# A change to a kernel

A Trainium2 kernel in Tile for eight cores. Each change is traced through the code before it is run; then its result is given, and at the end why.

## The inputs

From the reference program:

~~~python
kernel_name = 'mk_seq_postln_d1_jaxref_r4_468aad'
~~~

The reference program's inputs, by name, type and shape, before any split over the cores:

~~~text
L0_attn_x: bfloat16 [2, 1024, 512]
L0_attn_Wq: bfloat16 [512, 512]
L0_attn_bq: bfloat16 [512]
L0_attn_Bq: bfloat16 [16, 512]
L0_attn_Aq: bfloat16 [512, 16]
L0_attn_Wk: bfloat16 [512, 512]
L0_attn_bk: bfloat16 [512]
L0_attn_Bk: bfloat16 [16, 512]
L0_attn_Ak: bfloat16 [512, 16]
L0_attn_Wv: bfloat16 [512, 512]
L0_attn_bv: bfloat16 [512]
L0_attn_Bv: bfloat16 [16, 512]
L0_attn_Av: bfloat16 [512, 16]
L0_attn_Wo: bfloat16 [512, 512]
L0_attn_bo: bfloat16 [512]
L0_attn_Bo: bfloat16 [16, 512]
L0_attn_Ao: bfloat16 [512, 16]
L0_ffn_Wg: bfloat16 [512, 8]
L0_ffn_W1: bfloat16 [8, 512, 704]
L0_ffn_W3: bfloat16 [8, 512, 704]
L0_ffn_W2: bfloat16 [8, 704, 512]
L0_ffn_sw1: bfloat16 [512, 704]
L0_ffn_sw3: bfloat16 [512, 704]
L0_ffn_sw2: bfloat16 [704, 512]
~~~

## The kernel

This version passes the check below.

~~~python
import concourse.bass as bass
import concourse.tile as tile
from concourse import mybir
from concourse.masks import make_identity
dt = mybir.dt
BF, F32, F32R, U32, I32 = dt.bfloat16, dt.float32, dt.float32r, dt.uint32, dt.int32
AF = mybir.ActivationFunctionType
ALU = mybir.AluOpType
AX = mybir.AxisListType
GROUPS = [list(range(8))]
H = 704
NH = 6
SCALE = 32 ** -0.5
def input_shard_spec():
    r = ("core_a", "core_b", "hbm")
    spec = {}
    for n in "qkv":
        spec["L0_attn_W" + n] = (r, None)
        spec["L0_attn_A" + n] = (r, None)
        spec["L0_attn_b" + n] = (r,)
    for n in ("W1", "W3", "W2"):
        spec["L0_ffn_" + n] = (r, None, None)
    return spec
def kernel(tc, ins, outs):
    nc = tc.nc
    A = lambda n: ins["L0_attn_" + n]
    Fm = lambda n: ins["L0_ffn_" + n]
    out = outs[0]
    f32 = lambda ap: ap.bitcast(F32)
    pid_sp = nc.sync.partition_id()
    pid_dve = nc.vector.partition_id()
    oe_dram = nc.dram_tensor("oe_all", [8 * 256, 512], BF)
    PE = mybir.EngineType.PE
    with tc.sbuf_pool(name="c", bufs=1) as cp, tc.sbuf_pool(name="w", bufs=2) as wp, \
            tc.sbuf_pool(name="pp", bufs=6) as ppool, \
            tc.psum_pool(name="psA", bufs=2) as psA, tc.psum_pool(name="psB", bufs=3) as psB, \
            tc.psum_pool(name="psC", bufs=1) as psC:
        def big(nm):
            return psA.tile([128, 1024], F32, name=nm, tag="big")
        def stt(nm, d=F32):
            return psB.tile([128, 512 if d == F32 else 1024], d, name=nm, tag="st")
        def misc(nm, d=F32):
            return stt(nm, d)
        def accp(nm, d=F32):
            return psC.tile([128, 512 if d == F32 else 1024], d, name=nm, tag="acc")
        def evac(eng, o, i):
            (nc.vector.tensor_copy if eng == "v" else nc.scalar.copy)(o, i)
        def mm(o, l, r, start, stop):
            nc.tensor.matmul(o, l, r, start=start, stop=stop, skip_group_check=True)
        ct = lambda sh, d, nm, tag=None: cp.tile(sh, d, name=nm, tag=tag or nm)
        xrow = ct([128, 8, 512], BF, "xrow")
        xown = [ct([128, 512], BF, f"xown{b}") for b in range(2)]
        WQV, WK = ct([128, 512], BF, "WQV"), ct([64, 512], BF, "WK")
        AQV, AK = ct([128, 32], BF, "AQV"), ct([64, 16], BF, "AK")
        BQV, BK = ct([32, 512], BF, "BQV"), ct([16, 512], BF, "BK")
        bQV, bK = ct([128, 1], BF, "bQV"), ct([64, 1], BF, "bK")
        WO, AO, BO = ct([128, 4, 512], BF, "WO"), ct([128, 4, 16], BF, "AO"), ct([16, 512], BF, "BO")
        bo, bocol = ct([1, 512], BF, "bo"), ct([128, 4], BF, "bocol")
        Wg = ct([128, 4, 8], BF, "Wg")
        w13 = {n: ct([128, 4, H], BF, n) for n in ("W1", "W3", "sw1", "sw3")}
        w2 = {n: ct([128, NH, 512], BF, n) for n in ("W2", "sw2")}
        ident = ct([128, 128], BF, "ident")
        warm = ct([128, 512], BF, "warm")
        ms = tc.manual_schedule(engines={PE, mybir.EngineType.Activation, mybir.EngineType.SP})
        ms.__enter__()
        nc.vector.memset(warm[:], 0.0)
        make_identity(nc, ident[:])
        nc.vector.memset(AQV[:], 0.0)
        xv = A("x").rearrange("b (t p) d -> b p t d", p=128)
        def ldx(i, n=2):
            nc.sync.dma_start(xrow[:, i * n:(i + 1) * n, :], xv[0, :, i * n:(i + 1) * n, :])
        ldx(0)
        nc.scalar.dma_start(WK[:], A("Wk")[:, :])
        nc.scalar.dma_start(BK[:], A("Bk")[:, :])
        ldx(1)
        nc.scalar.dma_start(WQV[0:64, :], A("Wq")[:, :])
        ldx(2)
        nc.scalar.dma_start(WQV[64:128, :], A("Wv")[:, :])
        ldx(3)
        with nc.allow_non_contiguous_dma(reason="small"):
            nc.gpsimd.dma_start(AK[:], A("Ak")[:, :])
            nc.gpsimd.dma_start(bK[:], A("bk").rearrange("(p o) -> p o", o=1))
            nc.gpsimd.dma_start(AQV[0:64, 0:16], A("Aq")[:, :])
            nc.gpsimd.dma_start(AQV[64:128, 16:32], A("Av")[:, :])
            nc.gpsimd.dma_start(bQV[0:64, :], A("bq").rearrange("(p o) -> p o", o=1))
            nc.gpsimd.dma_start(bQV[64:128, :], A("bv").rearrange("(p o) -> p o", o=1))
            nc.scalar.dma_start(BQV[0:16, :], A("Bq")[:, :])
            nc.scalar.dma_start(BQV[16:32, :], A("Bv")[:, :])
            nc.sync.dma_start(xown[1][:], A("x")[1, bass.ds(pid_sp * 128, 128), :])
            nc.sync.dma_start(WO[:], A("Wo").rearrange("(o p) d -> p o d", p=128))
            nc.sync.dma_start(AO[:], A("Ao").rearrange("(o p) r -> p o r", p=128))
            nc.sync.dma_start(BO[:], A("Bo")[:, :])
            nc.sync.dma_start(Wg[:], Fm("Wg").rearrange("(c p) e -> p c e", p=128))
            nc.sync.dma_start(bo[:], A("bo").rearrange("(o d) -> o d", o=1))
            nc.sync.dma_start(bocol[:], A("bo").rearrange("(c p) -> p c", p=128))
            nc.sync.dma_start(xown[0][:], A("x")[0, bass.ds(pid_sp * 128, 128), :])
        def load13(n):
            src = Fm(n)
            src = src[0] if len(src.shape) == 3 else src
            for c in range(4):
                nc.sync.dma_start(w13[n][:, c, :], src[c * 128:(c + 1) * 128, :])
        def load2(n):
            src = Fm(n)
            src = src[0] if len(src.shape) == 3 else src
            for c in range(5):
                nc.sync.dma_start(w2[n][:, c, :], src[c * 128:(c + 1) * 128, :])
            nc.sync.dma_start(w2[n][0:64, 5, :], src[640:704, :])
        perm, permk = ct([128, 128], BF, "perm"), ct([64, 128], BF, "permk")
        selv, identr = ct([128, 64], F32R, "selv"), ct([128, 128], F32R, "identr")
        onecol = ct([128, 1], F32, "onecol")
        triu, ones = ct([128, 128], BF, "triu"), ct([128, 128], BF, "ones")
        iota, iota8, mhalf = ct([128, 256], BF, "iota"), ct([128, 8], F32, "iota8"), ct([128, 1], F32, "mhalf")
        nc.vector.memset(permk[:], 0.0)
        nc.vector.tensor_copy(permk[:, 0:32], ident[0:64, 0:32])
        nc.vector.tensor_copy(permk[:, 64:96], ident[0:64, 32:64])
        nc.vector.tensor_copy(perm[:, 0:32], ident[:, 0:32])
        nc.vector.tensor_copy(perm[:, 32:64], ident[:, 64:96])
        nc.vector.tensor_copy(perm[:, 64:96], ident[:, 32:64])
        nc.vector.tensor_copy(perm[:, 96:128], ident[:, 96:128])
        nc.vector.tensor_tensor(onecol[:], ident[:, 32:33], ident[:, 96:97], ALU.add)
        nc.vector.tensor_copy(selv[:, 0:32], ident[:, 32:64])
        nc.vector.tensor_copy(selv[:, 32:64], ident[:, 96:128])
        nc.gpsimd.tensor_copy(identr[:], ident[:])
        def consts2():
            nc.gpsimd.memset(ones[:], 1.0)
            nc.gpsimd.affine_select(out=triu[:], in_=ones[:], compare_op=ALU.is_ge, fill=0.0, base=0,
                                    pattern=[[1, 128]], channel_multiplier=-1)
            nc.gpsimd.iota(iota[:], [[1, 256]], base=0, channel_multiplier=0, allow_small_or_imprecise_dtypes=True)
            nc.gpsimd.iota(iota8[:], [[1, 8]], base=0, channel_multiplier=0, allow_small_or_imprecise_dtypes=True)
            nc.gpsimd.memset(mhalf[:], -0.5)
        atq, atk = ct([32, 128], BF, "atq"), ct([16, 128], BF, "atk")
        bias = ct([128, 2], F32, "bias")
        WTq, WTk = ct([128, 4, 128], F32R, "WTq"), ct([128, 4, 128], F32R, "WTk")
        xT0 = ct([128, 4, 1024], F32R, "xT0")
        xTs = ct([128, 4, 128], F32R, "xTs")
        xoT0 = ct([128, 4, 128], BF, "xoT0")
        xoT1 = ct([128, 4, 128], BF, "xoT1")
        xT1 = ct([128, 8, 4, 128], F32R, "xT1")
        QA = [ct([128, 1024], F32R, f"QA{b}") for b in range(2)]
        KZ = [ct([128, 1024], F32R, f"KZ{b}") for b in range(2)]
        KA = [ct([128, 1024], F32R, f"KA{b}") for b in range(2)]
        KS = [ct([128, 1024], F32R, f"KS{b}") for b in range(2)]
        QS = [ct([128, 1024], F32R, f"QS{b}") for b in range(2)]
        VA = [ct([128, 8, 2, 65], BF, f"VA{b}") for b in range(2)]
        for b in range(2):
            nc.gpsimd.memset(VA[b][:, :, :, 64:65], 1.0)
        def xtrans(t2):
            ps = psB.tile([128, 1024], BF, name="xtp", tag="st")
            v = ps[:].rearrange("p (c t) -> p c t", c=4)
            for tt in range(2):
                for c in range(4):
                    nc.tensor.transpose(v[:, c, tt * 128:(tt + 1) * 128],
                                        xrow[:, t2 * 2 + tt, c * 128:(c + 1) * 128], ident[:])
            evac("v", xT0[:, 0:2, t2 * 256:(t2 + 1) * 256], v[:, 0:2, :])
            evac("s", xT0[:, 2:4, t2 * 256:(t2 + 1) * 256], v[:, 2:4, :])
        wst = {}
        def wprep_a(nm, An, pm, at, R):
            aps = accp("aps")
            mm(aps[0:R, 0:128], An[:], pm[:], True, True)
            nc.vector.tensor_scalar(at[:], aps[0:R, 0:128], 0.5, None, ALU.mult)
        def wprep_w(nm, Wn, pm):
            wst[nm] = wps = big("wps")
            for c in range(4):
                s = slice(c * 128, (c + 1) * 128)
                mm(wps[:, s], Wn[:, s], pm[:], c == 0, False)
        def wprep_l(nm, Bn, at, WT):
            wps = wst[nm]
            for c in range(4):
                s = slice(c * 128, (c + 1) * 128)
                mm(wps[:, s], Bn[:, s], at[:], False, True)
            evac("s", WT[:], wps[:, 0:512].rearrange("p (c o) -> p c o", c=4))
        def dummy(n):
            wps_ = misc("warm")
            for i in range(n):
                mm(wps_[:], warm[:, 0:128], warm[:], True, True)
        def kq(b, hf, WT, dst, bc, eng, ps):
            s = slice(hf * 512, (hf + 1) * 512)
            for c in range(4):
                rhs = xT0[:, c, s] if b == 0 else xT1[:, hf * 4:hf * 4 + 4, c, :]
                mm(ps[:, 0:512], WT[:, c, :], rhs, c == 0, c == 3)
            if eng == "v":
                nc.vector.tensor_scalar(dst[b][:, s], ps[:, 0:512], bias[:, bc:bc + 1], None, ALU.add)
            else:
                nc.scalar.activation(dst[b][:, s], ps[:, 0:512], AF.Identity, bias=bias[:, bc:bc + 1])
        def kswap(b):
            nc.sync.dma_start(f32(KS[b][0:64, :]), f32(KZ[b][64:128, :]))
            nc.sync.dma_start(f32(KS[b][64:128, :]), f32(KZ[b][0:64, :]))
        def qswap(b, hf):
            s = slice(hf * 512, hf * 512 + 512)
            nc.sync.dma_start(f32(QS[b][0:64, s]), f32(QA[b][64:128, s]))
            nc.sync.dma_start(f32(QS[b][64:128, s]), f32(QA[b][0:64, s]))
        def ka(b, hf):
            s = slice(hf * 512, (hf + 1) * 512)
            nc.gpsimd.tensor_scalar(KA[b][:, s], f32(KZ[b][:, s]), onecol[:], None, ALU.add)
        def vprep(b, ps):
            for t in range(8):
                mm(ps[:, t * 64:(t + 1) * 64], QA[b][:, t * 128:(t + 1) * 128], selv[:], True, True)
            v = ps[:].rearrange("p (t h d) -> p t h d", t=8, h=2)
            nc.scalar.copy(VA[b][:, :, :, 0:32], v)
            nc.vector.tensor_tensor(VA[b][:, :, :, 32:64], v, VA[b][:, :, :, 0:32], ALU.subtract)
        def own_trans(b, ps):
            v = ps[:].rearrange("p (c t) -> p c t", c=8)[:, 0:4, :]
            for c in range(4):
                nc.tensor.transpose(v[:, c, :], xown[b][:, c * 128:(c + 1) * 128], ident[:])
            if b:
                nc.vector.tensor_copy(xTs[:], v)
                nc.gpsimd.tensor_copy(xoT1[:], f32(xTs[:]))
            else:
                nc.scalar.copy(xoT0[:], v)
        def ag(dst, src, pat="R p f -> S p R f"):
            with tc.collective(replica_groups=GROUPS, shared_outs=[dst], sems=1) as cc:
                (rs,) = cc.sems
                inc = cc.remote_dma_broadcast_einops(dst, src, remote_sem=rs, repeat=pat)
                cc.wait_inc(rs, inc, acquire=[dst])
        def ag2(b):
            with tc.collective(replica_groups=GROUPS, shared_outs=[XO[b][:], XA[b][:]], sems=2) as cc:
                i0 = cc.remote_dma_broadcast_einops(XO[b][:], oh[b][:], remote_sem=cc.sems[0], repeat="R p f -> S p R f")
                i1 = cc.remote_dma_broadcast_einops(XA[b][:], x1b[b][:], remote_sem=cc.sems[1], repeat="R p f -> S p R f")
                cc.wait_inc(cc.sems[0], i0, acquire=[XO[b][:]])
                cc.wait_inc(cc.sems[1], i1, acquire=[XA[b][:]])
        AT = [ct([128, 8, 64], F32R, f"ATok{b}") for b in range(2)]
        U = [(b, hf, h) for b in range(2) for hf in range(2) for h in range(2)]
        LEAD = 12
        smt, mng, accs_t, Pt, stp = {}, {}, {}, {}, {}
        def sm(s, t=None):
            u, i = divmod(s, 8)
            b, hf, h = U[u]
            qt, kk = divmod(i, 2)
            if i == 0:
                mng[u] = wp.tile([128, 4], F32R, name="mneg")
            if kk == 0:
                smt[u] = big("sm")
            swap = t is not None and U[t // 8][2] == h
            r = slice(64 * (1 - h), 64 * (1 - h) + 64) if swap else slice(64 * h, 64 * h + 64)
            q, k = (QS[b], KS[b]) if swap else (QA[b], KZ[b])
            mm(smt[u][:, kk * 512:(kk + 1) * 512], q[r, bass.ds(hf * 512 + qt, 128, step=4)],
               k[r, kk * 512:(kk + 1) * 512], True, True)
            if kk:
                nc.vector.tensor_reduce(mng[u][:, qt:qt + 1], smt[u][:], AX.X, ALU.max, negate=True)
            if i == 7:
                m = 64 * h + 32
                nc.sync.dma_start(f32(QA[b][m:m + 1, hf * 512:(hf + 1) * 512]), f32(mng[u][:]))
        def st(t):
            u, kt = divmod(t, 8)
            b, hf, h = U[u]
            r = slice(64 * h, 64 * h + 64)
            ps = stt("st")
            mm(ps[:], KA[b][r, kt * 128:(kt + 1) * 128], QA[b][r, hf * 512:(hf + 1) * 512], True, True)
            stp[t] = ps
        def ex_(t):
            Pt[t] = ppool.tile([128, 512], BF, name="P")
            nc.scalar.activation(Pt[t][:], stp[t][:], AF.Exp, scale=SCALE)
        def pv(t):
            if t < 0:
                return
            u, kt = divmod(t, 8)
            b, hf, h = U[u]
            if kt == 0:
                accs_t[u] = psC.tile([128, 4, 65], F32, name="acc", tag="acc")
            acc = accs_t[u]
            for qt in range(4):
                mm(acc[:, qt, :], Pt[t][:, qt * 128:(qt + 1) * 128], VA[b][:, kt, h, :],
                   kt == 0 and qt == 0, kt == 7)
            if kt == 7:
                a = wp.tile([128, 4, 65], F32, name="accs")
                nc.scalar.copy(a[:], acc[:])
                rc = wp.tile([128, 4, 1], F32, name="rc")
                nc.vector.reciprocal(rc[:], a[:, :, 64:65])
                tt = wp.tile([128, 4, 32], F32, name="tsum")
                e = nc.vector if u == 7 else nc.gpsimd
                e.tensor_tensor(tt[:], a[:, :, 0:32], a[:, :, 32:64], ALU.add)
                e.tensor_tensor(AT[b][:, hf * 4:hf * 4 + 4, h * 32:(h + 1) * 32], tt[:],
                                        rc[:].to_broadcast([128, 4, 32]), ALU.mult)
        WoT = ct([128, 4, 512], F32R, "WoT")
        aot = ct([16, 512], BF, "aot")
        aw = ct([16, 2, 8], BF, "aw")
        awf = ct([16, 8], F32, "awf")
        WoG = ct([128, 4, 8], F32R, "WoG")
        cs = ct([128, 8], F32, "cs")
        def prep_aot():
            ap = stt("aop", BF)
            for o in range(4):
                nc.tensor.transpose(ap[0:16, o * 128:(o + 1) * 128], AO[:, o, :], ident[:])
            nc.vector.tensor_scalar(aot[:], ap[0:16, 0:512], 0.5, None, ALU.mult)
        def prep_wo(c, gt=None):
            s = slice(c * 128, (c + 1) * 128)
            ps = (gt or stt)("wops")
            mm(ps[:], BO[:, s], aot[:], True, False)
            for o in range(4):
                mm(ps[:, o * 128:(o + 1) * 128], WO[:, o, s], ident[:], False, o == 3)
            evac("s", WoT[:, c, :], ps[:])
        def prep_g1():
            ps = accp("gps")
            for o in range(4):
                mm(ps[0:16, 0:8], AO[:, o, :], Wg[:, o, :], o == 0, o == 3)
            for o in range(4):
                mm(ps[:, 8:16], ones[:], Wg[:, o, :], o == 0, o == 3)
            nc.vector.tensor_scalar(awf[:], ps[0:16, 0:8], 0.5, None, ALU.mult)
            nc.vector.tensor_copy(cs[:], ps[:, 8:16])
            nc.vector.tensor_copy(aw[:, 0, :], awf[:])
            nc.vector.tensor_tensor(aw[:, 1, :], awf[:], aw[:, 0, :], ALU.subtract)
        def prep_g2(gt):
            ps = gt("gps")
            for c in range(4):
                s = slice(c * 128, (c + 1) * 128)
                o8 = ps[:, c * 8:(c + 1) * 8]
                for o in range(4):
                    mm(o8, WO[:, o, s], Wg[:, o, :], o == 0, False)
                mm(o8, BO[:, s], aw[:, 0, :], False, False)
                mm(o8, BO[:, s], aw[:, 1, :], False, True)
            nc.vector.tensor_copy(WoG[:].rearrange("p c e -> p (c e)"), ps[:, 0:32])
        AR = [ct([128, 8, 64], F32R, f"AR{b}") for b in range(2)]
        XA = [ct([128, 8, 512], BF, f"XA{b}", "xT1" if b else "XA0") for b in range(2)]
        XO = [ct([128, 8, 8], BF, f"XO{b}") for b in range(2)]
        x1 = [ct([128, 512], F32, f"x1_{b}") for b in range(2)]
        x1b = [ct([128, 512], BF, f"x1b_{b}") for b in range(2)]
        oh = [ct([128, 8], BF, f"oh_{b}") for b in range(2)]
        x1Tb = ct([128, 4, 256], BF, "x1Tb")
        ef = ct([128, 2, 1], F32, "ef")
        gate = ct([128, 2, 1], F32, "gate")
        idx8 = [ct([128, 8], U32, f"idx8_{b}") for b in range(2)]
        ATt = [ct([128, 4, 128], F32R, f"ATt{b}") for b in range(2)]
        def a2a(b):
            with tc.collective(replica_groups=GROUPS, shared_outs=[AR[b][:]], sems=1) as cc:
                (rs,) = cc.sems
                inc = cc.remote_dma_broadcast_einops(AR[b][:], AT[b][:], remote_sem=rs, rearrange="R p S f -> S p R f")
                cc.wait_inc(rs, inc, acquire=[AR[b][:]])
        def ln_stats(src, nm):
            st6 = wp.tile([128, 6], F32, name="st6" + nm)
            mv = wp.tile([128, 2], F32, name="mv" + nm)
            nc.vector.bn_stats(st6[:], src)
            nc.vector.bn_aggr(mv[:], st6[:])
            ve = wp.tile([128, 1], F32, name="ve" + nm)
            rs = wp.tile([128, 1], F32, name="rs" + nm)
            nc.vector.tensor_scalar(ve[:], mv[:, 1:2], 1e-5, None, ALU.add)
            nc.gpsimd.tensor_tensor(rs[:], ve[:], mhalf[:], ALU.pow)
            return mv, rs
        def post_t(b, gt):
            atp = gt("atp")
            for c in range(4):
                mm(atp[:, c * 128:(c + 1) * 128], AR[b][:, 2 * c:2 * c + 2, :].rearrange("p a f -> p (a f)"),
                   identr[:], True, True)
            evac("v", ATt[b][:], atp[:].rearrange("p (c o) -> p c o", c=4))
        ypt = {}
        def post_pre(b, gt):
            ypt[b] = gt("yp")
            mm(ypt[b][:], ident[:], xown[b][:], True, False)
            mm(ypt[b][:], ones[0:1, :], bo[:], False, False)
        def post_y(b):
            for c in range(4):
                mm(ypt[b][:], ATt[b][:, c, :], WoT[:, c, :], False, c == 3)
        lgt = {}
        def post_lg(b, gt):
            lgt[b] = lg = gt("lg")
            xoT = xoT1 if b else xoT0
            for c in range(4):
                mm(lg[:, 0:8], xoT[:, c, :], Wg[:, c, :], c == 0, False)
            for c in range(4):
                mm(lg[:, 0:8], bocol[:, c:c + 1].to_broadcast([128, 128]), Wg[:, c, :], False, False)
            for c in range(4):
                mm(lg[:, 0:8], ATt[b][:, c, :], WoG[:, c, :], False, c == 3)
        lnst = {}
        def post_ln_a(b, src):
            lgc = wp.tile([128, 8], F32, name="lgc")
            nc.vector.tensor_copy(lgc[:], lgt[b][:, 0:8])
            mv, rs = ln_stats(src, "a")
            nmean = wp.tile([128, 1], F32, name="nmean")
            nc.vector.tensor_scalar(nmean[:], mv[:, 0:1], -1.0, None, ALU.mult)
            lgs = wp.tile([128, 8], F32, name="lgs")
            nc.vector.scalar_tensor_tensor(lgs[:], cs[:], nmean[:], lgc[:], ALU.mult, ALU.add)
            mx = wp.tile([128, 8], F32, name="mx")
            nc.vector.max(mx[:], lgs[:])
            nc.vector.max_index(idx8[b][:], mx[:], lgs[:])
            nc.vector.tensor_scalar(oh[b][:], iota8[:], idx8[b][:, 0:1], None, ALU.is_equal)
            nc.vector.tensor_scalar(x1b[b][:], src, mv[:, 0:1], rs[:], ALU.subtract, ALU.mult)
            lnst[b] = (src, rs, nmean, mx, lgs)
        def post_ln_b(b):
            src, rs, nmean, mx, lgs = lnst[b]
            nmr = wp.tile([128, 1], F32, name="nmr")
            nc.gpsimd.tensor_tensor(nmr[:], nmean[:], rs[:], ALU.mult)
            nc.scalar.activation(x1[b][:], src, AF.Identity, bias=nmr[:], scale=rs[:])
            nm = wp.tile([128, 1], F32, name="nm")
            nc.vector.tensor_scalar(nm[:], mx[:, 0:1], rs[:], -1.0, ALU.mult, ALU.mult)
            ex = wp.tile([128, 8], F32, name="ex")
            se = wp.tile([128, 1], F32, name="se")
            nc.scalar.activation(ex[:], lgs[:], AF.Exp, bias=nm[:], scale=rs[:], accum_out=se[:])
            nc.vector.reciprocal(gate[:, b, :], se[:])
            nc.vector.tensor_copy(ef[:, b, :], idx8[b][:, 0:1])
        def x1trans(b, ps):
            v = ps[:].rearrange("p (c t) -> p c t", c=8)[:, 0:4, :]
            for c in range(4):
                nc.tensor.transpose(v[:, c, :], x1b[b][:, c * 128:(c + 1) * 128], ident[:])
            evac("v", x1Tb[:, :, b * 128:(b + 1) * 128], v)
        dummy(8)
        xtrans(0)
        wprep_a("k", AK, permk, atk, 16)
        wprep_w("k", WK, permk)
        xtrans(1)
        dummy(1)
        wprep_l("k", BK, atk, WTk)
        xtrans(2)
        wprep_a("q", AQV, perm, atq, 32)
        wprep_w("q", WQV, perm)
        xtrans(3)
        bps = accp("bps")
        mm(bps[:, 1:2], permk[:], bK[:], True, True)
        mm(bps[:, 0:1], perm[:], bQV[:], True, True)
        evac("v", bias[:], bps[:, 0:2])
        kq(0, 0, WTk, KZ, 1, "s", stt("kps"))
        wprep_l("q", BQV, atq, WTq)
        kq(0, 1, WTk, KZ, 1, "s", stt("kps"))
        own_trans(1, misc("owp", BF))
        ag(xT1[:].rearrange("p r c t -> p r (c t)"), xTs[:].rearrange("p c t -> p (c t)"))
        kq(0, 0, WTq, QA, 0, "v", misc("qps"))
        for s in range(4):
            sm(s)
        ka(0, 0)
        ka(0, 1)
        kswap(0)
        kq(0, 1, WTq, QA, 0, "s", stt("qps"))
        qswap(0, 0)
        consts2()
        vprep(0, accp("vps"))
        sm(4)
        sm(5)
        own_trans(0, misc("owp", BF))
        prep_aot()
        sm(6)
        sm(7)
        qswap(0, 1)
        prep_g1()
        prep_wo(0)
        sm(8)
        sm(9)
        prep_wo(1)
        sm(10)
        sm(11)
        fill = {
            0: lambda: kq(1, 0, WTk, KZ, 1, "s", misc("kps")),
            1: lambda: (kq(1, 1, WTk, KZ, 1, "s", misc("kps")), kswap(1), ka(1, 0), ka(1, 1)),
            3: lambda: (kq(1, 0, WTq, QA, 0, "s", misc("qps")), qswap(1, 0), load13("sw1")),
            5: lambda: (kq(1, 1, WTq, QA, 0, "s", misc("qps")), qswap(1, 1)),
            7: lambda: (vprep(1, misc("vps")), load13("sw3")),
            9: lambda: prep_wo(2, misc),
            11: lambda: (prep_wo(3, misc), load13("W1")),
            13: lambda: prep_g2(misc),
            15: lambda: load13("W3"),
            17: lambda: (a2a(0), load2("W2")),
            20: lambda: post_t(0, misc),
            21: lambda: (post_pre(0, misc), post_y(0), load2("sw2")),
        }
        ysb = ct([128, 512], F32, "ysb")
        def f22():
            evac("s", ysb[:], ypt[0][:])
            post_lg(0, misc)
            post_ln_a(0, ysb[:])
            ag2(0)
        fill[22] = f22
        fill[25] = lambda: post_ln_b(0)
        nsm = 12
        for g in range(32):
            for t in (2 * g, 2 * g + 1):
                st(t)
                tgt = min(64, t + 1 + 12 + min(4, g + 1))
                while nsm < tgt:
                    sm(nsm, t)
                    nsm += 1
            ex_(2 * g)
            ex_(2 * g + 1)
            pv(2 * g - 2)
            pv(2 * g - 1)
            if g in fill:
                fill[g]()
        pv(62)
        pv(63)
        a2a(1)
        G = ct([128, 16, 256], BF, "G", "xT0")
        posm = ct([128, 16], F32, "posm")
        xdT = ct([128, 4, 256], BF, "xdT")
        oh1 = ct([128, 16], F32, "oh1")
        tot = accp("PSpos")
        totv = tot[:, 0:128].rearrange("p (j e) -> p j e", j=16)
        xdp = big("xd0")
        xdv = xdp[:].rearrange("p (c s) -> p c s", c=4)
        def pos_mm(b):
            mm(totv[:, b * 8:b * 8 + 8, :], triu[:], XO[b][:], b == 0, False)
            for r in range(7):
                mm(totv[:, b * 8 + r + 1:b * 8 + 8, :], ones[:], XO[b][:, r:r + 1, :].to_broadcast([128, 7 - r, 8]),
                   False, False)
            if b == 0:
                for r in range(8):
                    mm(totv[:, 8:16, :], ones[:], XO[0][:, r:r + 1, :].to_broadcast([128, 8, 8]), False, False)
        def gmat(b):
            s = slice(b * 8, b * 8 + 8)
            oe_ = oh1[:, s].rearrange("p (r o) -> p r o", o=1)
            nc.vector.tensor_scalar(oe_, XO[b][:, :, bass.ds(pid_dve, 1)], -1000.0, 999.0, ALU.mult, ALU.add)
            nc.vector.tensor_tensor(posm[:, s].rearrange("p (r o) -> p r o", o=1),
                                    totv[:, s, bass.ds(pid_dve, 1)], oe_, ALU.add)
            for r in range(8):
                j = b * 8 + r
                e = nc.gpsimd if r % 3 == 2 else nc.vector
                e.tensor_scalar(G[:, j, :], iota[:], posm[:, j:j + 1], None, ALU.is_equal)
        def disp(b, rs):
            for r in rs:
                for c in range(4):
                    mm(xdv[:, c, :], XA[b][:, r, c * 128:(c + 1) * 128], G[:, b * 8 + r, :],
                       b == 0 and r == 0 and c % 2 == 0, b == 1 and r == 7)
        def ffn_h1(xt, wa, wb, hT, gt, m):
            mw = min(128, H - m * 128)
            s = slice(m * 128, m * 128 + mw)
            ab = gt("ab")
            for k, w in enumerate((wa, wb)):
                for c in range(4):
                    mm(ab[0:mw, k * 256:(k + 1) * 256], w[:, c, s], xt[:, c, :], c == 0, c == 3)
            sl = wp.tile([128, 256], F32, name="sl")
            nc.scalar.activation(sl[0:mw, :], ab[0:mw, 0:256], AF.Silu)
            nc.vector.tensor_tensor(hT[0:mw, m, :], sl[0:mw, :], ab[0:mw, 256:512], ALU.mult)
        def ffn_o(hT, w, ps, mt):
            for m in range(NH):
                mw = min(128, H - m * 128)
                mm(ps, hT[0:mw, m, mt * 128:(mt + 1) * 128], w[0:mw, m, :], m == 0, m == NH - 1)
        hS, hE = ct([128, NH, 256], BF, "hS", "KA0"), ct([128, NH, 256], BF, "hE", "KA1")
        y0 = [ct([128, 512], F32, f"y0_{b}", f"KZ{b}") for b in range(2)]
        pos_mm(0)
        gmat(0)
        post_pre(1, stt)
        disp(0, range(0, 5))
        post_t(1, stt)
        post_y(1)
        post_lg(1, stt)
        disp(0, range(5, 8))
        x1trans(0, psB.tile([128, 1024], BF, name="x1tp", tag="st"))
        post_ln_a(1, ypt[1][:])
        ag2(1)
        x1trans(1, psB.tile([128, 1024], BF, name="x1tp", tag="st"))
        post_ln_b(1)
        for m in range(3):
            ffn_h1(x1Tb, w13["sw1"], w13["sw3"], hS, stt, m)
        pos_mm(1)
        gmat(1)
        ffn_h1(x1Tb, w13["sw1"], w13["sw3"], hS, stt, 3)
        disp(1, range(8))
        evac("v", xdT[:, 0:2, :], xdv[:, 0:2, :])
        evac("s", xdT[:, 2:4, :], xdv[:, 2:4, :])
        ffn_h1(x1Tb, w13["sw1"], w13["sw3"], hS, stt, 4)
        kg, idxf = ct([128, 2, 1], F32, "kg"), ct([128, 2, 1], F32, "idxf")
        idxi = ct([128, 2], I32, "idxi")
        for b in range(2):
            j8 = wp.tile([128, 8], F32, name="j8")
            ps_ = wp.tile([128, 1], F32, name="ps_")
            nc.vector.tensor_tensor(j8[:], totv[:, bass.ds(pid_dve + b * 8, 1), :].rearrange("p a e -> p (a e)"),
                                    oh[b][:], ALU.mult)
            nc.vector.tensor_reduce(ps_[:], j8[:], AX.X, ALU.max)
            nc.vector.tensor_scalar(kg[:, b, :], ps_[:], 256.5, gate[:, b, :], ALU.is_le, ALU.mult)
            nc.vector.tensor_scalar(ps_[:], ps_[:], -1.0, 255.0, ALU.add, ALU.min)
            nc.vector.scalar_tensor_tensor(idxf[:, b, :], ef[:, b, :], 256.0, ps_[:], ALU.mult, ALU.add)
            nc.vector.tensor_copy(idxi[:, b:b + 1], idxf[:, b, :])
        for m in range(6):
            ffn_h1(xdT, w13["W1"], w13["W3"], hE, stt, m)
        oes = [ct([128, 512], BF, f"oes{m}") for m in range(2)]
        oev = oe_dram[:, :].rearrange("(r m p) f -> m p r f", m=2, p=128)
        for mt in range(2):
            op = accp("op") if mt else big("op")
            ffn_o(hE, w2["W2"], op[:, 0:512], mt)
            evac("v" if mt else "s", oes[mt][:], op[:, 0:512])
        with tc.collective(replica_groups=GROUPS, shared_outs=[oe_dram[:, :]], sems=2) as cc:
            incs = []
            for mt in range(2):
                incs.append(cc.remote_dma_broadcast_einops(oev[mt], oes[mt][:], remote_sem=cc.sems[mt],
                                                           repeat="R p f -> S p R f"))
            for mt in range(2):
                cc.wait_inc(cc.sems[mt], incs[mt], acquire=[oe_dram[:, :]])
        ffn_h1(x1Tb, w13["sw1"], w13["sw3"], hS, stt, 5)
        for b in range(2):
            sp = stt("sp")
            ffn_o(hS, w2["sw2"], sp[:], b)
            nc.vector.tensor_tensor(y0[b][:], x1[b][:], sp[:], ALU.add)
        ms.__exit__(None, None, None)
        FO = [ct([128, 512], BF, f"FO{b}") for b in range(2)]
        FA = [ct([128, 8, 512], BF, f"FA{b}", "xrow" if b else "WoT") for b in range(2)]
        for b in range(2):
            rows = wp.tile([128, 512], BF, name="rows")
            nc.gpsimd.indirect_dma_start(out=rows[:], out_offset=None, in_=oe_dram[:, :],
                                         in_offset=bass.IndirectOffsetOnAxis(ap=idxi[:, b:b + 1].bitcast(U32), axis=0))
            y = wp.tile([128, 512], F32, name="y")
            nc.vector.scalar_tensor_tensor(y[:], rows[:], kg[:, b, :], y0[b][:], ALU.mult, ALU.add)
            mv, rs = ln_stats(y[:], "f")
            nc.vector.tensor_scalar(FO[b][:], y[:], mv[:, 0:1], rs[:], ALU.subtract, ALU.mult)
        for b in range(2):
            ag(FA[b][:], FO[b][:])
            nc.sync.dma_start(out[b, :, :].rearrange("(r p) f -> p r f", p=128), FA[b][:])
~~~

## The check

Each version is built for the chip and then run in the instruction-level simulator with its race detector on. The run must end, and the outputs must be finite and agree with the reference within bounds. A version can fail by a data race, a semaphore race, a deadlock, NaN or inf, wrong values, a read of memory that it has not written, or a refusal by the build. The simulator fills memory that was never written with NaN and refuses most reads of bytes that still belong to an earlier tile. Tile gives a tile its slot at its first write; tiles of one tag take their slots in the order in which the code first writes them, while other ready work may be reordered; a deadlock over slots is found when the kernel is built.

## Change 1, to the kernel above

~~~diff
--- before.py
+++ after.py
@@ -29,7 +29,7 @@
     f32 = lambda ap: ap.bitcast(F32)
     pid_sp = nc.sync.partition_id()
     pid_dve = nc.vector.partition_id()
-    oe_dram = nc.dram_tensor("oe_all", [8 * 256, 512], BF)
+    oe_dram = [nc.dram_tensor(f"oe_all{b}", [8 * 256, 512], BF) for b in range(2)]
     PE = mybir.EngineType.PE
     with tc.sbuf_pool(name="c", bufs=1) as cp, tc.sbuf_pool(name="w", bufs=2) as wp, \
             tc.sbuf_pool(name="pp", bufs=6) as ppool, \
@@ -446,8 +446,9 @@
             13: lambda: prep_g2(misc),
             15: lambda: load13("W3"),
             17: lambda: (a2a(0), load2("W2")),
-            20: lambda: post_t(0, misc),
-            21: lambda: (post_pre(0, misc), post_y(0), load2("sw2")),
+            19: lambda: post_pre(0, misc),
+            20: lambda: (post_t(0, misc), load2("sw2")),
+            21: lambda: post_y(0),
         }
         ysb = ct([128, 512], F32, "ysb")
         def f22():
@@ -456,7 +457,7 @@
             post_ln_a(0, ysb[:])
             ag2(0)
         fill[22] = f22
-        fill[25] = lambda: post_ln_b(0)
+        fill[28] = lambda: post_ln_b(0)
         nsm = 12
         for g in range(32):
             for t in (2 * g, 2 * g + 1):
@@ -476,20 +477,20 @@
         a2a(1)
         G = ct([128, 16, 256], BF, "G", "xT0")
         posm = ct([128, 16], F32, "posm")
-        xdT = ct([128, 4, 256], BF, "xdT")
+        xdT = [ct([128, 4, 256], BF, f"xdT{b}") for b in range(2)]
         oh1 = ct([128, 16], F32, "oh1")
         tot = accp("PSpos")
         totv = tot[:, 0:128].rearrange("p (j e) -> p j e", j=16)
-        xdp = big("xd0")
-        xdv = xdp[:].rearrange("p (c s) -> p c s", c=4)
+        xdv = {}
         def pos_mm(b):
-            mm(totv[:, b * 8:b * 8 + 8, :], triu[:], XO[b][:], b == 0, False)
+            o = 8 * b
+            mm(totv[:, o:o + 8, :], triu[:], XO[b][:], b == 0, False)
             for r in range(7):
-                mm(totv[:, b * 8 + r + 1:b * 8 + 8, :], ones[:], XO[b][:, r:r + 1, :].to_broadcast([128, 7 - r, 8]),
+                mm(totv[:, o + r + 1:o + 8, :], ones[:], XO[b][:, r:r + 1, :].to_broadcast([128, 7 - r, 8]),
                    False, False)
             if b == 0:
                 for r in range(8):
-                    mm(totv[:, 8:16, :], ones[:], XO[0][:, r:r + 1, :].to_broadcast([128, 8, 8]), False, False)
+                    mm(tot[:, 128:136], ones[:], XO[0][:, r, :], False, False)
         def gmat(b):
             s = slice(b * 8, b * 8 + 8)
             oe_ = oh1[:, s].rearrange("p (r o) -> p r o", o=1)
@@ -498,13 +499,17 @@
                                     totv[:, s, bass.ds(pid_dve, 1)], oe_, ALU.add)
             for r in range(8):
                 j = b * 8 + r
-                e = nc.gpsimd if r % 3 == 2 else nc.vector
-                e.tensor_scalar(G[:, j, :], iota[:], posm[:, j:j + 1], None, ALU.is_equal)
+                nc.vector.tensor_scalar(G[:, j, :], iota[:], posm[:, j:j + 1], None, ALU.is_equal)
         def disp(b, rs):
+            if 0 in rs:
+                xdv[b] = big("xd")[:].rearrange("p (c s) -> p c s", c=4)
             for r in rs:
                 for c in range(4):
-                    mm(xdv[:, c, :], XA[b][:, r, c * 128:(c + 1) * 128], G[:, b * 8 + r, :],
-                       b == 0 and r == 0 and c % 2 == 0, b == 1 and r == 7)
+                    mm(xdv[b][:, c, :], XA[b][:, r, c * 128:(c + 1) * 128], G[:, b * 8 + r, :],
+                       r == 0 and c % 2 == 0, r == 7)
+        def disp_out(b):
+            evac("v", xdT[b][:, 0:2, :], xdv[b][:, 0:2, :])
+            evac("s", xdT[b][:, 2:4, :], xdv[b][:, 2:4, :])
         def ffn_h1(xt, wa, wb, hT, gt, m):
             mw = min(128, H - m * 128)
             s = slice(m * 128, m * 128 + mw)
@@ -519,73 +524,121 @@
             for m in range(NH):
                 mw = min(128, H - m * 128)
                 mm(ps, hT[0:mw, m, mt * 128:(mt + 1) * 128], w[0:mw, m, :], m == 0, m == NH - 1)
-        hS, hE = ct([128, NH, 256], BF, "hS", "KA0"), ct([128, NH, 256], BF, "hE", "KA1")
+        hS = ct([128, NH, 256], BF, "hS", "KA0")
+        hE = [ct([128, NH, 256], BF, "hE0", "KS0"), ct([128, NH, 256], BF, "hE1", "KA1")]
         y0 = [ct([128, 512], F32, f"y0_{b}", f"KZ{b}") for b in range(2)]
-        pos_mm(0)
-        gmat(0)
-        post_pre(1, stt)
-        disp(0, range(0, 5))
-        post_t(1, stt)
-        post_y(1)
-        post_lg(1, stt)
-        disp(0, range(5, 8))
-        x1trans(0, psB.tile([128, 1024], BF, name="x1tp", tag="st"))
-        post_ln_a(1, ypt[1][:])
-        ag2(1)
-        x1trans(1, psB.tile([128, 1024], BF, name="x1tp", tag="st"))
-        post_ln_b(1)
-        for m in range(3):
-            ffn_h1(x1Tb, w13["sw1"], w13["sw3"], hS, stt, m)
-        pos_mm(1)
-        gmat(1)
-        ffn_h1(x1Tb, w13["sw1"], w13["sw3"], hS, stt, 3)
-        disp(1, range(8))
-        evac("v", xdT[:, 0:2, :], xdv[:, 0:2, :])
-        evac("s", xdT[:, 2:4, :], xdv[:, 2:4, :])
-        ffn_h1(x1Tb, w13["sw1"], w13["sw3"], hS, stt, 4)
         kg, idxf = ct([128, 2, 1], F32, "kg"), ct([128, 2, 1], F32, "idxf")
         idxi = ct([128, 2], I32, "idxi")
-        for b in range(2):
+        n0 = ct([128, 8], F32, "n0")
+        oes = [[ct([128, 512], BF, f"oes{b}{m}") for m in range(2)] for b in range(2)]
+        FO = [ct([128, 512], BF, f"FO{b}") for b in range(2)]
+        FA = [ct([128, 8, 512], BF, f"FA{b}", "xrow" if b else "WoT") for b in range(2)]
+        def idx(b):
+            tl_ = totv[:, bass.ds(pid_dve + b * 8, 1), :].rearrange("p a e -> p (a e)")
             j8 = wp.tile([128, 8], F32, name="j8")
             ps_ = wp.tile([128, 1], F32, name="ps_")
-            nc.vector.tensor_tensor(j8[:], totv[:, bass.ds(pid_dve + b * 8, 1), :].rearrange("p a e -> p (a e)"),
-                                    oh[b][:], ALU.mult)
+            pg_ = wp.tile([128, 1], F32, name="pg_")
+            if b == 0:
+                nc.vector.tensor_copy(n0[:], tot[:, 128:136])
+            nc.vector.tensor_tensor(j8[:], tl_, oh[b][:], ALU.mult)
             nc.vector.tensor_reduce(ps_[:], j8[:], AX.X, ALU.max)
-            nc.vector.tensor_scalar(kg[:, b, :], ps_[:], 256.5, gate[:, b, :], ALU.is_le, ALU.mult)
-            nc.vector.tensor_scalar(ps_[:], ps_[:], -1.0, 255.0, ALU.add, ALU.min)
-            nc.vector.scalar_tensor_tensor(idxf[:, b, :], ef[:, b, :], 256.0, ps_[:], ALU.mult, ALU.add)
+            if b:
+                nc.vector.tensor_tensor(j8[:], n0[:], oh[b][:], ALU.mult)
+                nc.vector.tensor_reduce(pg_[:], j8[:], AX.X, ALU.max)
+                nc.vector.tensor_tensor(pg_[:], pg_[:], ps_[:], ALU.add)
+            else:
+                pg_ = ps_
+            nc.vector.tensor_scalar(kg[:, b, :], pg_[:], 256.5, gate[:, b, :], ALU.is_le, ALU.mult)
+            nc.vector.tensor_scalar(idxf[:, b, :], ps_[:], -1.0, 255.0, ALU.add, ALU.min)
+            nc.vector.scalar_tensor_tensor(idxf[:, b, :], ef[:, b, :], 256.0, idxf[:, b, :], ALU.mult, ALU.add)
             nc.vector.tensor_copy(idxi[:, b:b + 1], idxf[:, b, :])
-        for m in range(6):
-            ffn_h1(xdT, w13["W1"], w13["W3"], hE, stt, m)
-        oes = [ct([128, 512], BF, f"oes{m}") for m in range(2)]
-        oev = oe_dram[:, :].rearrange("(r m p) f -> m p r f", m=2, p=128)
-        for mt in range(2):
-            op = accp("op") if mt else big("op")
-            ffn_o(hE, w2["W2"], op[:, 0:512], mt)
-            evac("v" if mt else "s", oes[mt][:], op[:, 0:512])
-        with tc.collective(replica_groups=GROUPS, shared_outs=[oe_dram[:, :]], sems=2) as cc:
-            incs = []
+        def h1e(b, ms_):
+            for m in ms_:
+                ffn_h1(xdT[b], w13["W1"], w13["W3"], hE[b], stt, m)
+        def h1s(ms_):
+            for m in ms_:
+                ffn_h1(x1Tb, w13["sw1"], w13["sw3"], hS, stt, m)
+        def exp_o(b):
+            op = big("op")
             for mt in range(2):
-                incs.append(cc.remote_dma_broadcast_einops(oev[mt], oes[mt][:], remote_sem=cc.sems[mt],
-                                                           repeat="R p f -> S p R f"))
-            for mt in range(2):
-                cc.wait_inc(cc.sems[mt], incs[mt], acquire=[oe_dram[:, :]])
-        ffn_h1(x1Tb, w13["sw1"], w13["sw3"], hS, stt, 5)
-        for b in range(2):
+                ffn_o(hE[b], w2["W2"], op[:, mt * 512:(mt + 1) * 512], mt)
+                evac("v" if mt else "s", oes[b][mt][:], op[:, mt * 512:(mt + 1) * 512])
+        def send_oe(cc, b, k):
+            oev = oe_dram[b][:, :].rearrange("(r m p) f -> m p r f", m=2, p=128)
+            return [cc.remote_dma_broadcast_einops(oev[mt], oes[b][mt][:], remote_sem=cc.sems[k + mt],
+                                                   repeat="R p f -> S p R f") for mt in range(2)]
+        def shared_o(b):
             sp = stt("sp")
             ffn_o(hS, w2["sw2"], sp[:], b)
             nc.vector.tensor_tensor(y0[b][:], x1[b][:], sp[:], ALU.add)
-        ms.__exit__(None, None, None)
-        FO = [ct([128, 512], BF, f"FO{b}") for b in range(2)]
-        FA = [ct([128, 8, 512], BF, f"FA{b}", "xrow" if b else "WoT") for b in range(2)]
-        for b in range(2):
+        def final(b):
             rows = wp.tile([128, 512], BF, name="rows")
-            nc.gpsimd.indirect_dma_start(out=rows[:], out_offset=None, in_=oe_dram[:, :],
+            nc.gpsimd.indirect_dma_start(out=rows[:], out_offset=None, in_=oe_dram[b][:, :],
                                          in_offset=bass.IndirectOffsetOnAxis(ap=idxi[:, b:b + 1].bitcast(U32), axis=0))
             y = wp.tile([128, 512], F32, name="y")
             nc.vector.scalar_tensor_tensor(y[:], rows[:], kg[:, b, :], y0[b][:], ALU.mult, ALU.add)
             mv, rs = ln_stats(y[:], "f")
             nc.vector.tensor_scalar(FO[b][:], y[:], mv[:, 0:1], rs[:], ALU.subtract, ALU.mult)
-        for b in range(2):
-            ag(FA[b][:], FO[b][:])
+        def store(b):
             nc.sync.dma_start(out[b, :, :].rearrange("(r p) f -> p r f", p=128), FA[b][:])
+        pos_mm(0)
+        gmat(0)
+        disp(0, range(0, 8))
+        disp_out(0)
+        yl = {}
+        def yl_y(nm):
+            yl[0] = big(nm)
+            return yl[0][:, 0:512]
+        ypt1 = big("yp1")
+        ypt[1] = ypt1[:, 0:512]
+        mm(ypt[1], ident[:], xown[1][:], True, False)
+        mm(ypt[1], ones[0:1, :], bo[:], False, False)
+        x1trans(0, psB.tile([128, 1024], BF, name="x1tp", tag="st"))
+        post_t(1, stt)
+        h1e(0, [0])
+        post_y(1)
+        post_lg(1, lambda nm: ypt1[:, 512:1024])
+        h1e(0, [1, 2])
+        src1 = ypt[1]
+        lgc = wp.tile([128, 8], F32, name="lgc")
+        nc.vector.tensor_copy(lgc[:], lgt[1][:, 0:8])
+        post_ln_a(1, src1)
+        with tc.collective(replica_groups=GROUPS, shared_outs=[XO[1][:], XA[1][:], oe_dram[0][:, :]], sems=4) as cc:
+            i0 = cc.remote_dma_broadcast_einops(XO[1][:], oh[1][:], remote_sem=cc.sems[0], repeat="R p f -> S p R f")
+            i1 = cc.remote_dma_broadcast_einops(XA[1][:], x1b[1][:], remote_sem=cc.sems[1], repeat="R p f -> S p R f")
+            h1e(0, [3, 4, 5])
+            exp_o(0)
+            i2 = send_oe(cc, 0, 2)
+            cc.wait_inc(cc.sems[0], i0, acquire=[XO[1][:]])
+            cc.wait_inc(cc.sems[1], i1, acquire=[XA[1][:]])
+            for mt in range(2):
+                cc.wait_inc(cc.sems[2 + mt], i2[mt], acquire=[oe_dram[0][:, :]])
+        idx(0)
+        x1trans(1, psB.tile([128, 1024], BF, name="x1tp", tag="st"))
+        h1s([0, 1])
+        pos_mm(1)
+        gmat(1)
+        h1s([2])
+        disp(1, range(8))
+        disp_out(1)
+        h1s([3])
+        post_ln_b(1)
+        h1e(1, range(3))
+        h1s([4, 5])
+        h1e(1, range(3, 6))
+        shared_o(0)
+        final(0)
+        exp_o(1)
+        idx(1)
+        shared_o(1)
+        with tc.collective(replica_groups=GROUPS, shared_outs=[oe_dram[1][:, :], FA[0][:]], sems=3) as cc:
+            i1 = send_oe(cc, 1, 0)
+            i0 = cc.remote_dma_broadcast_einops(FA[0][:], FO[0][:], remote_sem=cc.sems[2], repeat="R p f -> S p R f")
+            for mt in range(2):
+                cc.wait_inc(cc.sems[mt], i1[mt], acquire=[oe_dram[1][:, :]])
+            cc.wait_inc(cc.sems[2], i0, acquire=[FA[0][:]])
+        final(1)
+        store(0)
+        ms.__exit__(None, None, None)
+        ag(FA[1][:], FO[1][:])
+        store(1)
~~~

### Trace

1. The hunks, in diff order.
- `oe_dram` becomes two DRAM tensors `oe_all0` and `oe_all1`.
- `fill`: `post_pre(0)` moves to 19, `post_t(0)` with `load2("sw2")` to 20, `post_y(0)` to 21 and `post_ln_b(0)` to 28.
- `xdT` becomes two tiles, and `xdv` a dict of `big` tiles (pool psA, two slots of two banks).
- `pos_mm(0)` writes batch-0 counts to `tot[:, 128:136]` instead of columns 64 to 127. `gmat` uses VectorE only.
- `disp` makes its own PSUM tile per batch. `disp_out` is new.
- `hE` becomes two tiles on tags KS0 and KA1. `n0` is new, `oes` becomes four tiles, and `FO`/`FA` move up.
- `idx` adds `pg_` (pool w). `exp_o`, `send_oe`, `shared_o`, `final` and `store` wrap the old tail.
- The tail is reordered, with one collective of four semaphores and one of three. `ypt1` and an extra `lgc` are added.

2. Position counts. Does leaving columns 64 to 127 unwritten in `pos_mm(0)` break `pos_mm(1)`? The `triu` matmul with `b == 0` starts the group and clears the `has_written` bits of its whole bank, as the Trainium skill states on its PSUM page. Columns 128:136 are then overwritten at r = 0 and accumulated for r = 1 to 7. In `pos_mm(1)` columns 64:128 still have clear bits, so the `triu` matmul overwrites and the `ones` matmuls add. `XO[0][:, r, :]` is [128, 8], matching its output.

3. Index values. For batch 1, `ps_` is the position within the batch, and `pg_` adds the batch-0 count of the chosen expert. The cap 256.5 is tested on `pg_`, while the row uses `ps_` in `oe_dram[1]`. `min(ps_ - 1, 255)` plus 256 times an expert of at most 7 gives at most 2047, within 2048 rows. `gmat` applies -1 for the own expert and +999 otherwise, so each batch has its own 256 slots. `gate[0]` comes from fill 28 and `gate[1]` from `post_ln_b(1)`, both before their `idx`. The values close.

4. PSUM slots of tag "big". First writes run xd0, yp1, op0, xd1, op1. Xd0 is released by `disp_out(0)` before op0. Yp1 is read until `post_ln_b(1)`, which stands after `disp_out(1)` on the manually ordered ScalarE. Could xd1 wait for yp1? The slots come from a free pool, and op0's slot is freed by the two evacuations in `exp_o(0)`, so xd1 takes that one. Two live tiles, two slots. Only strict rotation would close a cycle, and the allocator is described as a free pool.

5. Bank use in yp1. Columns 0:512 hold `yp` and 512:1024 hold `lg`, one 2 KiB bank each. The `start` of `post_lg` clears only the second bank, so the sum in `ypt[1]` survives. The extra `lgc` before `post_ln_a` is a written but unread tile with two slots on its tag; it is harmless.

6. Reused SBUF tags. `hE0` is 6 x 256 x 2 = 3072 bytes in KS0's 4096. KS0's readers are batch-0 score matmuls, finished before `h1e(0, ...)`. FA0 is 8192 bytes in WoT's 8192; its last local reader is `post_y(1)`, well before the collective that writes it, and `shared_outs=[..., FA[0][:]]` declares it to peers. `load2("sw2")` moves earlier but touches only w2.

7. Collective with work inside. `h1e(0, [3, 4, 5])` and `exp_o(0)` run between sends and waits. `i2` uses semaphores 2 and 3, while `i0` and `i1` use 0 and 1; each has one wait. The second collective uses 0, 1 and 2. No semaphore carries two broadcasts within one collective. Whether the builder accepts matmuls in that body is not shown by the printed lines.

8. SBUF space. The growth is about 4 KiB, so is there room? Bytes per partition, padded to 32, for pool c of the old code:
- xrow 8192, xown 2048, WQV and WK 2048, AQV and AK 96, BQV and BK 2048, bQV and bK 64: 14496.
- WO 4096, AO 128, BO 1024, bo 1024, bocol 32, Wg 64: 20864.
- w13 4 x 5632 = 22528, w2 2 x 6144 = 12288: 55680.
- ident 256, warm 1024, perm and permk 512, selv 256, identr 512, onecol 32, triu and ones 512, iota 512, iota8 and mhalf 64: 59360.
- atq and atk 512, bias 32, WTq and WTk 4096, xT0 16384, xTs 2048, xoT0 and xoT1 2048, xT1 16384: 100864.
- QA, KZ, KA, KS and QS 10 x 4096 = 40960, VA 4160, AT 4096: 150080.
- WoT 8192, aot 1024, aw, awf and cs 96, WoG 128: 159520.
- AR 4096, XA0 8192, XO 256, x1 4096, x1b 2048, oh 64, x1Tb 2048, ef and gate 64, idx8 64, ATt 4096: 184544.
- ysb 2048, posm and oh1 128, xdT 2048, kg, idxf and idxi 96, oes 2048, FO 2048: 192960. G, hS, hE, y0, XA1 and FA share tags.

9. The other pools. Pool pp is 6 x 1024 = 6144. Pool w per buffer: mneg 32, accs 1056, rc 32, tsum 512, lgc 32, the four `ln_stats` tiles under two names 256, nmean, lgs and mx 96, nmr 32, nm, ex and se 96, sl 1024, j8 and ps_ 64, rows 1024, y 2048, in all 6304. Doubled it is 12608. The old total is 192960 + 6144 + 12608 = 211712.

10. The limit. The Trainium skill's SBUF page gives 224 KiB active minus 16 KiB of descriptor scratch, about 208 KiB usable. The old kernel fits with about 1,200 bytes left, in agreement with its pass.

11. The new total. The second `xdT` adds 2048, two more `oes` add 2048, `n0` adds 32, and `pg_` adds 2 x 32 = 64. `hE0` adds nothing, because of KS0. No existing tile is dropped. The growth is 4192, giving 215904, which exceeds about 208 KiB by about 3,000. Could a shared tag shrink this? `xdT{b}`, `oes{b}{m}` and `n0` pass no tag to `ct`, so each takes its own name as tag in a pool with one slot per tag. Nothing reclaims those bytes. The overflow stands, unless less than 16 KiB is reserved.

12. Remaining place: the tail. `final(0)` reads `oe_dram[0]` after waits with `acquire=[oe_dram[0][:, :]]`, `final(1)` after those on `oe_dram[1]`, and `store(0)` after the wait on FA0. `y0[b]` is written by `shared_o(b)` before each `final`. These close.

13. Weighing. The arithmetic and orderings traced close. The slot order of "big" and the long collective body are only possible troubles. The SBUF sum is the concrete fault: about 1,200 bytes were free and 4192 are asked for, which would be met at allocation, before any run. The forecast is a refusal by the build for lack of space, with the remaining doubt on the exact reserve.

Verdict before the run: the build refuses it (chance of passing: 17 in 100).

### Result

The version was refused by the build.

~~~text
ValueError: Not enough space for pool "pp" with 6 kb per partition, max_allocated=0 in MemoryType.SB. There was 3 kb per partition left
Pool allocated at kernel.py:42
~~~

## Trying a fix

Step 11 found this: its total of 215904 exceeds about 208 KiB by about 3,000, so pool "pp", which asks 6144 bytes ("6 kb"), meets only about 3,100, the message's "3 kb". The two untagged `xdT` tiles can take the dead, equally large slots of `WTk` and `WTq`.

~~~diff
--- before.py
+++ after.py
@@ -478,5 +478,5 @@
         G = ct([128, 16, 256], BF, "G", "xT0")
         posm = ct([128, 16], F32, "posm")
-        xdT = [ct([128, 4, 256], BF, f"xdT{b}") for b in range(2)]
+        xdT = [ct([128, 4, 256], BF, f"xdT{b}", "WTq" if b else "WTk") for b in range(2)]
         oh1 = ct([128, 16], F32, "oh1")
         tot = accp("PSpos")
~~~

Sharing removes 4096 bytes, so the sum falls from 215904 to 211808, with about 1,100 spare. The last `kq` calls, at fill 1 and fill 5, release `WTk` and `WTq` long before `disp_out`. Local engines alone touch these slots. The doubt left is a fault that the refusal hid: the order of the "big" slots around `yp1`, or matmuls inside the collective of four semaphores. Chance of passing: 70 in 100.

The patched version passed the check.

The run confirms that the freed space is enough and that the build accepts the "big" slots and the matmuls inside the collective; the patched version was not run on a chip. The patch cures the fault and keeps the whole change. `xdT` now waits for the last `kq` readers, which come long before. The dead `QS0` and `QS1` slots would also hold these tiles.

## Why change 1 failed

Pool "c" has one buffer per tag, and `ct` uses the tile's own name as the tag when none is given, so each untagged name holds its bytes for the whole kernel, dead or not. The limit comes from the Trainium skill's SBUF page. Before the change, one `xdT` and two `oes` left about 1,200 bytes free, and that margin alone protected pool "pp".

For the check the patch cures the fault: pool "c" drops from 197088 to 192992 bytes.

On a chip. The build refuses this version, so no program exists and nothing reaches a chip.

The trace in hindsight. Step 11 decided it, on the sums of steps 8 to 10. Recounting every line of 8 and 9 gives the same 192960 and 12608.

The doubt over the reserve closes, since the space left agrees with the message. Step 4 rested on a free pool of "big" slots, and step 7 left open whether the builder accepts matmuls inside a collective. The patched version keeps both and passes the check, so neither fails there.

To carry over. When a change adds or splits tiles, count each new or enlarged tag in padded bytes times its buffers, sum this over all SBUF pools open together and compare it with the space left. If it does not fit, look for tiles already dead and at least as large, whose tags the new ones can share.
